# A change to a kernel

A Trainium2 kernel in raw Bass. Each change is traced through the code before it is run; then its result is given, and at the end why.

## The inputs

From the reference program:

~~~python
kernel_name = 'mk_decoder_postln_d2_seqx_r8_daa6f8'
~~~

The reference program's inputs, by name, type and shape:

~~~text
x: float32 [64, 64, 128]
ctx_1024: float32 [64, 64, 128]
mask_BxS2_bk0: bool [64, 64]
L0_attn_Wq: float32 [128, 128]
L0_attn_bq: float32 [128]
L0_attn_Wk: float32 [128, 128]
L0_attn_bk: float32 [128]
L0_attn_Wv: float32 [128, 128]
L0_attn_bv: float32 [128]
L0_attn_Wo: float32 [128, 128]
L0_attn_bo: float32 [128]
L0_attn_rel_bias: float32 [16, 257]
L0_xattn_Wq: float32 [128, 128]
L0_xattn_Wk: float32 [128, 128]
L0_xattn_Wv: float32 [128, 128]
L0_xattn_Wo: float32 [128, 128]
L0_ffn_Ws1: float32 [128, 64]
L0_ffn_Ws2: float32 [64, 128]
L0_ffn_W1: float32 [8, 128, 64]
L0_ffn_W2: float32 [8, 64, 128]
L0_ffn_Wr: float32 [128, 8]
L1_attn_proj_mat: float32 [8, 128]
L1_attn_Wq: float32 [128, 128]
L1_attn_bq: float32 [128]
L1_attn_Wk: float32 [128, 128]
L1_attn_bk: float32 [128]
L1_attn_Wv: float32 [128, 128]
L1_attn_bv: float32 [128]
L1_attn_Wo: float32 [128, 128]
L1_attn_bo: float32 [128]
L1_xattn_g1: float32 [128]
L1_xattn_b1: float32 [128]
L1_xattn_g2: float32 [128]
L1_xattn_b2: float32 [128]
L1_xattn_Wq: float32 [128, 1024]
L1_xattn_Wkv: float32 [128, 2048]
L1_xattn_Wout: float32 [1024, 128]
L1_ffn_norm1_w: float32 [128]
L1_ffn_w1: float32 [512, 128]
L1_ffn_act_scale: float32 [1]
L1_ffn_act_bias: float32 [1]
L1_ffn_norm2_w: float32 [512]
L1_ffn_w2: float32 [128, 512]
~~~

## The kernel

This version passes the check below. Parts that the changes do not touch are left out, as marked.

~~~python
from contextlib import ExitStack
import numpy as np
import concourse.bass as bass
from concourse import mybir
F32 = mybir.dt.float32
BF16 = mybir.dt.bfloat16
I32 = mybir.dt.int32
ALU = mybir.AluOpType
ACT = mybir.ActivationFunctionType
AX = mybir.AxisListType
P = 128
S = 64
B = 64
H = 16
DH = 8
NT = B * S // P
T = 4
G = NT // T
GB = 2 * T
PAIRS = H // 2
# ... lines 21 to 31 left out
def columns(widths):
    at, where = 0, {}
    for name, width in widths.items():
        where[name] = (at, at + width)
        at += width
    return where, at
class Count:
    def __init__(self, i, per):
        self.i, self.per = i, per
    def __call__(self, n):
        assert 1 <= n <= self.per
        return self.i * self.per + n
class Chain:
    def __init__(self, eng, sem, i, per):
        self.eng, self.sem, self.at, self.n = eng, sem, Count(i, per), 0
    def __call__(self, ins):
        self.n += 1
        ins.then_inc(self.sem, 1)
        self.eng.wait_ge(self.sem, self.at(self.n))
class Norm:
    def __init__(self, sb):
        self.sums, self.stats, self.moments = sb("sums", [P, T, P]), sb("stats", [P, T, 6]), sb("mom", [P, T, 2])
def residual_step(nc, c, norm, step, tile, t, branch, x):
    step(nc.vector.tensor_tensor(norm.sums[:, t, :], branch, x, ALU.add))
# ... lines 56 to 63 stand in the diff
    nc.vector.tensor_scalar(c["stream"][:, bass.ds(i * T, T), :], norm.sums[:, :, :], 1.0, None, ALU.mult)
    for t in range(T):
        last = nc.vector.bn_aggr(norm.moments[:, t, :], norm.stats[:, t, :])
    step(last)
    return keep_moments(nc, c, norm, i)
def keep_moments(nc, c, norm, i):
    return nc.vector.tensor_scalar(c["moments"][:, bass.ds(i * T, T), :], norm.moments[:, :, :], 1.0, None, ALU.mult)
def attention_phase(nc, ctx, c, name, cross):
    sb = lambda n, shape, dt=F32: ctx.enter_context(nc.sbuf_tensor(f"{name}_{n}", shape, dt))
    sem = lambda n: c["sem"](f"{name}_{n}")
    w = c["w"]
    k = c["const"]
    stream, moments, rstd, ps = c["stream"], c["moments"], c["rstd"], c["psum"]
    pre = "c_" if cross else "a_"
    scale = float(DH) ** -0.5
    xs = sb("xs", [P, T, P])
    xT = sb("xT", [P, T * P])
    QT = sb("QT", [P, T * P])
    KT = sb("KT", [P, T * P])
    KX = sb("KX", [P, 2, 2, H, S])
    V2 = sb("V2", [P, GB, PAIRS, VW])
    prob = sb("prob", [P, 2, H, S])
    probT = sb("probT", [P, 2, PAIRS, P])
    top = sb("top", [P, 2, H])
    inv = sb("inv", [P, 2, H])
    ao = sb("ao", [P, 2, P])
    aoT = sb("aoT", [P, 2, P])
    norm = Norm(sb)
    if cross:
# ... lines 93 to 101 stand in the diff
            @block.sync
# ... lines 103 to 135 stand in the diff
                                                (cT if cross else xT)[:, b * S:(b + 1) * S], w(pre + "wv"), start=True, stop=True)
                last.then_inc(s["v_ps"], 1)
            def scores(g, t):
                tile = Count(g, T)
                pe.wait_ge(s["kx"], tile(t + 1))
                if t == 0:
                    pe.wait_ge(s["proj_sb"], Count(g, 2)(2))
                elif t == 1:
                    pe.wait_ge(s["v_sb"], Count(g, 1)(1))
                else:
                    pe.wait_ge(s["shifted"], tile(t - 1))
                for half in range(2):
                    for b in range(2):
                        last = nc.tensor.matmul(
                            ps[b * S:(b + 1) * S, 2 * (t % 2) + half, :], QT[:, t * P + b * S:t * P + (b + 1) * S],
                            KX[:, t % 2, b, half * 8:half * 8 + 8, :], start=True, stop=True)
                last.then_inc(s["scores"], 1)
            def turn_probs(g, t):
                pe.wait_ge(s["exped"], Count(g, T)(t + 1))
                if t >= 1:
                    pe.wait_ge(s["pT_sb"], Count(g, T)(t))
                for j in range(PAIRS):
                    last = nc.tensor.transpose(ps[:, 4 + j // 4, (j % 4) * P:(j % 4 + 1) * P],
                                               prob[:, t % 2, 2 * j:2 * j + 2, :], k("ident"))
                last.then_inc(s["pT_ps"], 1)
            def turn_out(g, t):
                pe.wait_ge(s["ao_ready"], Count(g, T)(t + 1))
                nc.tensor.transpose(ps[:, 6, 256:256 + P], ao[:, t % 2, :], k("ident")).then_inc(s["aoT_ps"], 1)
# ... lines 164 to 166 left out
                if t == T - 1:
                    last.then_inc(s["out_ps"], 1)
            def weigh(g, t):
                pe.wait_ge(s["pT_sb"], Count(g, T)(t + 1))
                for j in range(PAIRS):
                    for b in range(2):
                        last = nc.tensor.matmul(ps[b * S:(b + 1) * S, 6, j * VW:(j + 1) * VW],
                                                probT[:, t % 2, j, b * S:(b + 1) * S],
# ... lines 175 to 205 stand in the diff
                main(g, True)
# ... lines 207 to 224 stand in the diff
                                     scale=scale if cross else 1.0).then_inc(s["exped"], 1)
            def turned_probs(g, t):
                act.wait_ge(s["pT_ps"], Count(g, T)(t + 1))
                nc.scalar.copy(probT[:, t % 2, :, :], ps[:, 4:6, :].rearrange("p a (b q) -> p (a b) q", b=4)
                               ).then_inc(s["pT_sb"], 1)
            def turned_out(g, t):
# ... lines 231 to 251 stand in the diff
            main(G - 1, False)
        @block.vector
        def _(dve):
            def stage(g):
                for t in range(T):
                    tile = g * T + t
                    last = nc.vector.tensor_scalar(xs[:, t, :], stream[:, bass.ds(tile, 1), :],
# ... lines 259 to 264 stand in the diff
                else:
# ... lines 266 to 275 stand in the diff
                dve.wait_ge(s["v_ps"], Count(g, 1)(1))
                for q in range(2):
                    for par in range(2):
                        src = ps[par * S:(par + 1) * S, 2 + q, :].rearrange("p (b j e d) -> p b j e d", b=4, e=2, d=DH)[:, :, :, par, :]
                        dst = V2[par * S:(par + 1) * S, 4 * q:4 * q + 4, :, par * DH:(par + 1) * DH]
                        if cross:
                            last = nc.vector.tensor_copy(dst, src)
                        else:
                            bv = w("a_bv")[par * S:(par + 1) * S, :].rearrange("p (j e d) -> p j e d", e=2, d=DH)[:, :, par, :]
                            last = nc.vector.tensor_tensor(dst, src, bv.unsqueeze(1).to_broadcast([S, 4, PAIRS, DH]), ALU.add)
                last.then_inc(s["v_sb"], 1)
            def soften(g, t):
                step = Chain(dve, s["softening"], g * T + t, SOFTENING)
                dve.wait_ge(s["scores"], Count(g, T)(t + 1))
                if t >= 2:
                    dve.wait_ge(s["pT_ps"], Count(g, T)(t - 1))
                sc = ps[:, 2 * (t % 2):2 * (t % 2) + 2, :].rearrange("p a (h q) -> p (a h) q", q=S)
                if not cross:
                    step(nc.vector.tensor_tensor(prob[:, t % 2, :, :], sc, c["relbias"][:, :, :], ALU.add))
                    sc = prob[:, t % 2, :, :]
                step(nc.vector.tensor_reduce(top[:, t % 2, :], sc, AX.X, ALU.max))
                nc.vector.tensor_tensor(prob[:, t % 2, :, :], sc, top[:, t % 2, :].unsqueeze(2).to_broadcast([P, H, S]),
                                        ALU.subtract).then_inc(s["shifted"], 1)
            def divide(g, t):
                dve.wait_ge(s["pv_ps"], Count(g, T)(t + 1))
                pv = ps[:, 6, 0:PAIRS * VW].rearrange("p (j v) -> p j v", v=VW)
                nc.vector.reciprocal(inv[:, t % 2, :].rearrange("p (j e) -> p j e", e=2), pv[:, :, 2 * DH:VW]
                                     ).then_inc(s["inverse"], 1)
                dve.wait_ge(s["inverse"], Count(g, T)(t + 1))
                nc.vector.tensor_tensor(
                    ao[:, t % 2, :].rearrange("p (j e d) -> p j e d", e=2, d=DH),
                    pv[:, :, 0:2 * DH].rearrange("p j (e d) -> p j e d", e=2),
# ... lines 308 to 334 stand in the diff
            soften(0, 0)
            with dve.Fori(0, G - 1) as g:
                main(g, True)
            main(G - 1, False)
# ... lines 339 to 349 stand in the diff
                nc.gpsimd.tensor_tensor(
# ... lines 351 to 364 stand in the diff
def stage_tiles(nc, c, xs, i):
    for t in range(T):
        tile = i * T + t
        last = nc.vector.tensor_scalar(xs[:, t, :], c["stream"][:, bass.ds(tile, 1), :], c["moments"][:, bass.ds(tile, 1), 0],
                                       c["rstd"][:, bass.ds(tile, 1)], ALU.subtract, ALU.mult)
    return last
def experts_phase(nc, ctx, c, name):
    sb = lambda n, shape, dt=F32: ctx.enter_context(nc.sbuf_tensor(f"{name}_{n}", shape, dt))
    s = {n: c["sem"](f"{name}_{n}") for n in (
        "staged xT_ps xT_sb logits_ps pad_zero gap expgap prob up pick relu_done gated hidden down_ps down_sb y_ps "
        "steps tile_done turn_done").split()}
    w, ps = c["w"], c["psum"]
    E, F = 8, 64
    C = E * F // P
    xs, xT, norm = sb("xs", [P, T, P]), sb("xT", [P, T * P]), Norm(sb)
# ... lines 380 to 383 left out
    STEPS = 5 + 2 * T
    with nc.Block() as block:
        @block.tensor
        def _(pe):
            pe.wait_ge(s["pad_zero"], 1)
            with pe.Fori(0, G) as i:
                one, up, down = Count(i, 1), Count(i, C + 1), Count(i, C)
                pe.wait_ge(s["staged"], one(1))
                for t in range(T):
                    last = nc.tensor.transpose(ps[:, 0, t * P:(t + 1) * P], xs[:, t, :], c["const"]("ident"))
                last.then_inc(s["xT_ps"], 1)
                pe.wait_ge(s["xT_sb"], one(1))
# ... lines 396 to 429 left out
                last.then_inc(s["y_ps"], 1)
                pe.wait_ge(s["turn_done"], one(1))
        @block.scalar
        def _(act):
            with act.Fori(0, G) as i:
                one, up, down = Count(i, 1), Count(i, C + 1), Count(i, C)
                act.wait_ge(s["xT_ps"], one(1))
                nc.scalar.copy(xT[:, :], ps[:, 0, :]).then_inc(s["xT_sb"], 1)
# ... lines 438 to 458 left out
                nc.scalar.copy(yT[:, :], ps[:, 6, :]).then_inc(s["down_sb"], 1)
                act.wait_ge(s["turn_done"], one(1))
        @block.vector
        def _(dve):
            nc.vector.memset(hid[:, C, :], 0.0).then_inc(s["pad_zero"], 1)
            with dve.Fori(0, G) as i:
                one, up, down = Count(i, 1), Count(i, C + 1), Count(i, C)
                step = Chain(dve, s["steps"], i, STEPS)
                stage_tiles(nc, c, xs, i).then_inc(s["staged"], 1)
# ... lines 468 to 486 left out
                for t in range(T):
                    if t == 0:
                        dve.wait_ge(s["y_ps"], one(1))
                    residual_step(nc, c, norm, step, i * T + t, t, ps[:, 7, t * P:(t + 1) * P], xs[:, t, :]).then_inc(s["tile_done"], 1)
                dve.wait_ge(s["tile_done"], Count(i, T)(T))
                assert step.n == STEPS, step.n
                keep_moments(nc, c, norm, i).then_inc(s["turn_done"], 1)
                dve.wait_ge(s["turn_done"], one(1))
def fourier_phase(nc, ctx, c, name):
    sb = lambda n, shape, dt=F32: ctx.enter_context(nc.sbuf_tensor(f"{name}_{n}", shape, dt))
    s = {n: c["sem"](f"{name}_{n}") for n in (
        "consts v_zero staged xT_ps xT_sb qkv_ps qk_sb v_sb z_ps reduced wrapped feats kv_ps kv_sb kvT_ps kvT_sb o_ps o_sb "
        "y_ps yT_sb yt_ps steps tile_done turn_done").split()}
    w, ps = c["w"], c["psum"]
# ... lines 501 to 507 left out
    xs, xT, norm = sb("xs", [P, T, P]), sb("xT", [P, T * P]), Norm(sb)
# ... lines 509 to 520 left out
    STEPS = UPG + 2 * T
    with nc.Block() as block:
        @block.tensor
        def _(pe):
            pe.wait_ge(s["consts"], 6)
            with pe.Fori(0, G) as i:
# ... lines 527 to 605 left out
                for par in range(2):
                    for q in range(Q4):
                        if par == 0:
                            pe.wait_ge(s["o_sb"], quarter(q + 1))
                        at = (par * Q4 + q) * P
# ... lines 611 to 613 left out
                last.then_inc(s["y_ps"], 1)
                pe.wait_ge(s["yT_sb"], one(1))
                for t in range(T):
                    last = nc.tensor.transpose(ps[:, 7, t * P:(t + 1) * P], yT[:, t * P:(t + 1) * P], c["const"]("ident"))
                last.then_inc(s["yt_ps"], 1)
                pe.wait_ge(s["turn_done"], one(1))
        @block.scalar
        def _(act):
# ... lines 622 to 625 left out
            with act.Fori(0, G) as i:
                one, per_tile, unit, quarter = Count(i, 1), Count(i, T), Count(i, UPG), Count(i, Q4)
                act.wait_ge(s["xT_ps"], one(1))
                nc.scalar.copy(xT[:, :], ps[:, 6, :]).then_inc(s["xT_sb"], 1)
                act.wait_ge(s["qkv_ps"], one(1))
                nc.scalar.activation(qT[:, :], ps[:, 4, :], ACT.Identity, bias=qb[:, :], scale=turn_scale)
                nc.scalar.activation(kT[:, :], ps[:, 5, :], ACT.Identity, bias=kb[:, :], scale=turn_scale).then_inc(s["qk_sb"], 1)
                def features(n):
# ... lines 634 to 650 left out
                    nc.scalar.activation(cos, view(wrap[:, n % 2, :]), ACT.Sin, bias=half_pi[:, :], scale=-TWO_PI).then_inc(s["feats"], 1)
                for n in range(UPG):
                    features(n)
                    v = n - T * KU
                    if n < T * KU:
                        if n % 2 == 0 and n >= 2:
# ... lines 657 to 660 left out
                            nc.scalar.copy(kvs[:, :, :, :], ps[:, 4:6, :].rearrange("p a (b e m) -> p (a b) e m", b=2, e=2)).then_inc(s["kv_sb"], 1)
                    elif v == 0:
                        act.wait_ge(s["kv_ps"], per_tile(T))
                        act.wait_ge(s["kvT_ps"], per_tile(T - 1))
                        nc.scalar.copy(kvs[:, :, :, :], ps[:, 4:6, :].rearrange("p a (b e m) -> p (a b) e m", b=2, e=2)).then_inc(s["kv_sb"], 1)
                act.wait_ge(s["y_ps"], one(1))
                nc.scalar.activation(yT[:, :].rearrange("p (t b s) -> p b t s", b=2, s=S),
                                     ps[:, 6, :].rearrange("p (b t s) -> p b t s", b=2, s=S), ACT.Identity,
                                     bias=w("f_bo")).then_inc(s["yT_sb"], 1)
                act.wait_ge(s["turn_done"], one(1))
        @block.vector
        def _(dve):
# ... lines 673 to 675 left out
            with dve.Fori(0, G) as i:
                one, per_tile, unit, quarter = Count(i, 1), Count(i, T), Count(i, UPG), Count(i, Q4)
                step = Chain(dve, s["steps"], i, STEPS)
                stage_tiles(nc, c, xs, i).then_inc(s["staged"], 1)
# ... lines 680 to 685 left out
                last.then_inc(s["v_sb"], 1)
# ... lines 687 to 714 left out
                for t in range(T):
                    if t == 0:
                        dve.wait_ge(s["yt_ps"], one(1))
                    residual_step(nc, c, norm, step, i * T + t, t, ps[:, 7, t * P:(t + 1) * P], xs[:, t, :]).then_inc(s["tile_done"], 1)
                dve.wait_ge(s["tile_done"], per_tile(T))
                assert step.n == STEPS, step.n
                keep_moments(nc, c, norm, i).then_inc(s["turn_done"], 1)
                dve.wait_ge(s["turn_done"], one(1))
        @block.gpsimd
        def _(pool):
            nc.gpsimd.tensor_tensor(projX[:, :, :], w("f_proj").unsqueeze(1).to_broadcast([P, H, M]),
                                    c["const"]("headmask").unsqueeze(2).to_broadcast([P, H, M]), ALU.mult).then_inc(s["consts"], 1)
def latents_phase(nc, ctx, c, name):
# ... lines 728 to 734 stand in the diff
    momc = sb("momc", [P, NT, 2])
    rstd2, rstdc = sb("rstd2", [P, NT]), sb("rstdc", [P, NT])
    keep, drop, bias = sb("keep", [P, NT]), sb("drop", [P, NT]), sb("bias", [P, B])
    A, N = sb("A", [P, H, P]), sb("N", [P, H, P])
    ident, ident16 = c["const"]("ident"), c["ident16"]
    ones16, ones32 = sb("ones16", [P, P], BF16), sb("ones32", [P, P])
    with ExitStack() as early:
        load = lambda n, shape, dt=F32: early.enter_context(nc.sbuf_tensor(f"{name}_{n}", shape, dt))
        mats = load("mats", [P, 4, PAIRS, P])
        cs = load("cs", [P, NT, P])
        mask = load("mask", [P, NT + B], mybir.dt.uint8)
        stats, momt = load("stats2", [P, T, 6]), load("momt", [P, T, 2])
        with nc.Block() as block:
            @block.sync
            def _(sp):
                sp.dma_start(mats[:, :, :, :], c["l_mats"]).then_inc(s["mats_in"], 16)
                sp.dma_start(mask[:, :], c["mask"]).then_inc(s["mats_in"], 16)
                sp.dma_start(cs[:, :, :], c["ctx"]).then_inc(s["ctx_in"], 16)
            @block.tensor
            def _(pe):
                pe.wait_ge(s["mats_in"], 32)
                for h in range(H):
# ... lines 757 to 760 left out
                    at = (h % 8 // 2) * P
                    nc.tensor.matmul(ps[:, par, at:at + P], mats[r, 0, h // 2, :], mats[r, 1, h // 2, :], start=True, stop=True)
# ... lines 763 to 766 left out
            def _(act):
                for q in range(2):
                    act.wait_ge(s["ab_ps"], q + 1)
                    for par in range(2):
                        heads = slice(8 * q + par, 8 * q + 8, 2)
                        nc.scalar.activation(A[:, heads, :], ps[:, par, :].rearrange("p (h d) -> p h d", d=P), ACT.Copy,
                                             scale=0.125).then_inc(s["ab_sb"], 1)
                        nc.scalar.copy(N[:, heads, :], ps[:, 2 + par, :].rearrange("p (h d) -> p h d", d=P)).then_inc(s["ab_sb"], 1)
# ... lines 775 to 778 left out
            def _(dve):
# ... lines 780 to 790 left out
                dve.wait_ge(s["ctx_in"], 16)
                with dve.Fori(0, G) as i:
                    step = Chain(dve, s["prep_steps"], i, 2)
# ... lines 794 to 796 left out
                    dve.sem_inc(s["taken"], 1)
# ... lines 798 to 800 left out
                    nc.vector.tensor_scalar(momc[:, bass.ds(i * T, T), :], momt[:, :, :], 1.0, None, ALU.mult).then_inc(s["prep"], 1)
                dve.wait_ge(s["prep"], G + 2)
                nc.vector.tensor_scalar(rstdc[:, :], momc[:, :, 1], LN_EPS, None, ALU.add).then_inc(s["stats2"], 1)
# ... lines 804 to 809 left out
    craw, xs = sb("craw", [P, T, P]), sb("xs", [P, T, P])
    gx = sb("gx", [P, 2, T, P])
    XT, XT16 = sb("XT", [P, GB, 2, S]), sb("XT16", [P, GB, 2 * S], BF16)
    X = sb("X", [P, GB, P])
    th, th16 = sb("th", [P, GB, H, S]), sb("th16", [P, GB, H, S], BF16)
    top, diag = sb("top", [P, 4, PAIRS]), sb("diag", [P, 3, PAIRS, P], BF16)
    prob = sb("prob", [P, 4, 2, 512])
    recip = sb("recip", [P, 2, 512])
    share = sb("share", [P, 2, 2, 2, 512])
# ... lines 819 to 823 left out
    with nc.Block() as block:
        @block.sync
        def _(sp):
            sp.dma_start(craw[:, :, :], c["ctx"][:, 0:T, :]).then_inc(s["ctx_in"], 16)
            with sp.Fori(1, G) as i:
                sp.wait_ge(s["scaled"], i)
                sp.dma_start(craw[:, :, :], c["ctx"][:, bass.ds(i * T, T), :]).then_inc(s["ctx_in"], 16)
        @block.tensor
        def _(pe):
            def heads(g, gathered):
                one, head = Count(g, 1), Count(g, H)
                pe.wait_ge(s["staged"], one(1))
# ... lines 836 to 841 left out
                for h in range(H):
                    if h in BETWEEN and gathered is not None:
                        gather(gathered, BETWEEN[h])
                    if h >= 4:
                        pe.wait_ge(s["th_sb"], head(h - 3))
                    nc.tensor.matmul(ps[:, h % 4, :], A[:, h, :], XT[:, :, 1, :], start=True, stop=True).then_inc(s["th_ps"], 1)
            def keys_back(g):
                for b in range(GB):
                    last = nc.tensor.transpose(ps[:, 4 + b // 4, (b % 4) * P:(b % 4 + 1) * P], XT[:, b, :, :], ident)
                last.then_inc(s["X_ps"], 1)
            def rough(g, b):
                if b == 0:
                    pe.wait_ge(s["th16"], Count(g, H)(H))
                    pe.wait_ge(s["XT16"], Count(g, 1)(1))
                else:
                    pe.wait_ge(s["top"], Count(g, GB)(b))
                for j in range(PAIRS):
                    last = nc.tensor.matmul(ps[:, j // 4, (j % 4) * P:(j % 4 + 1) * P], th16[:, b, 2 * j:2 * j + 2, :],
                                            XT16[:, b, :], start=True, stop=True)
                last.then_inc(s["rough"], 1)
            def scores(g, b):
                batch = Count(g, GB)
                if b >= 1:
                    pe.wait_ge(s["exped"], batch(b))
                for q in range(2):
                    nc.tensor.matmul(ps[:, 2 + q, :], XT[:, b, :, :], th[:, b, 8 * q:8 * q + 8, :], start=True, stop=False)
                pe.wait_ge(s["diag"], batch(b + 1))
                for q in range(2):
                    last = nc.tensor.matmul(ps[:, 2 + q, :], ones16[:, :], diag[:, b % 3, 4 * q:4 * q + 4, :], start=False, stop=True)
                last.then_inc(s["scores"], 1)
            def sums(g, p):
                pe.wait_ge(s["exped"], Count(g, GB)(2 * p + 2))
# ... lines 874 to 880 stand in the diff
                        last = nc.tensor.matmul(ps[at:at + 32, 6 + p % 2, :], ones32[:, 0:32], prob[:, (2 * p + b) % 4, q, :],
                                                start=True, stop=True)
                last.then_inc(s["sums"], 1)
            def gather(g, b):
                if b == 0:
                    pe.wait_ge(s["X_sb"], Count(g, 1)(1))
                else:
                    pe.wait_ge(s["px_sb"], Count(g, GB)(b))
                for q in range(2):
                    last = nc.tensor.matmul(ps[:, 4 + q, :], X[:, b, :], prob[:, b % 4, q, :], start=True, stop=True)
                last.then_inc(s["px_ps"], 1)
            def start(g):
                keys_back(g)
                rough(g, 0)
                rough(g, 1)
            def main(g):
                for b in range(GB):
                    scores(g, b)
                    if b + 2 < GB:
                        rough(g, b + 2)
                    if b % 2 == 1:
                        sums(g, b // 2)
                    if b >= LAG:
                        gather(g, b - LAG)
            def combine(g):
                pe.wait_ge(s["px_sb"], Count(g, GB)(GB))
                for h in range(H):
                    last = nc.tensor.matmul(ps[:, 6, :], N[:, h, :], px[:, h, :, :], start=(h == 0), stop=(h == H - 1))
                last.then_inc(s["y_ps"], 1)
            def finish(g):
                pe.wait_ge(s["yT_sb"], Count(g, 1)(1))
                for t in range(T):
                    last = nc.tensor.transpose(ps[:, 7, t * P:(t + 1) * P], yT[:, t * P:(t + 1) * P], ident)
                last.then_inc(s["yt_ps"], 1)
# ... lines 915 to 928 left out
        def _(act):
            def heads(g):
# ... lines 931 to 933 left out
                nc.scalar.copy(XT[:, :, 0, :], ps[:, 1, :].rearrange("p (b s) -> p b s", s=S)).then_inc(s["XT_sb"], 1)
                for h in range(H):
                    act.wait_ge(s["th_ps"], head(h + 1))
                    nc.scalar.copy(th[:, :, h, :], ps[:, h % 4, :].rearrange("p (b s) -> p b s", s=S)).then_inc(s["th_sb"], 1)
                    if h == 0:
                        act.wait_ge(s["XT_sb"], one(1))
                        nc.scalar.copy(XT16[:, :, :], XT[:, :, :, :].rearrange("p b a s -> p b (a s)")).then_inc(s["XT16"], 1)
            def main(g):
                batch = Count(g, GB)
                for b in range(GB):
                    act.wait_ge(s["scores"], batch(b + 1))
                    if b >= 4:
                        act.wait_ge(s["px_ps"], batch(b - 3))
                    nc.scalar.activation(prob[:, b % 4, :, :], ps[:, 2:4, :], ACT.Exp,
                                         bias=bias_now[:, b:b + 1]).then_inc(s["exped"], 1)
            def finish(g):
                act.wait_ge(s["y_ps"], Count(g, 1)(1))
                nc.scalar.copy(yT[:, :], ps[:, 6, :]).then_inc(s["yT_sb"], 1)
# ... lines 952 to 959 left out
        def _(dve):
            def prepare(g, after):
                if after is not None:
                    dve.wait_ge(s["latT_ps"], after)
                dve.wait_ge(s["ctx_in"], 16 * g + 32)
                for t in range(T):
                    tile = g * T + t
                    nc.vector.tensor_scalar(lat[:, t, :], c["stream"][:, bass.ds(tile, 1), :], c["moments"][:, bass.ds(tile, 1), 0],
                                            rstd2[:, bass.ds(tile, 1)], ALU.subtract, ALU.mult)
                    nc.vector.tensor_scalar(xs[:, t, :], c["stream"][:, bass.ds(tile, 1), :], c["moments"][:, bass.ds(tile, 1), 0],
                                            c["rstd"][:, bass.ds(tile, 1)], ALU.subtract, ALU.mult)
# ... lines 971 to 976 left out
                nc.vector.tensor_scalar(c["stream"][:, bass.ds(g * T, T), :], xs[:, :, :], 1.0, None, ALU.mult)
            def heads(g, gathered):
                head = Count(g, H)
                for h in range(H):
                    if h in BETWEEN and gathered is not None:
                        divide(gathered, BETWEEN[h])
                    dve.wait_ge(s["th_sb"], head(h + 1))
                    nc.vector.tensor_copy(th16[:, :, h, :], th[:, :, h, :]).then_inc(s["th16"], 1)
            def divide(g, b):
                batch = Count(g, GB)
                dve.wait_ge(s["px_ps"], batch(b + 1))
                dve.wait_ge(s["share"], Count(g, 2 * GB)(2 * b + 2))
                nc.vector.tensor_tensor(px[:, :, b, :], ps[:, 4:6, :].rearrange("p a (h s) -> p (a h) s", s=S),
                                        share[:, (b // 2) % 2, b % 2, :, :].rearrange("p a (h s) -> p (a h) s", s=S),
                                        ALU.mult).then_inc(s["px_sb"], 1)
            def row_tops(g, b):
                dve.wait_ge(s["rough"], Count(g, GB)(b + 1))
                nc.vector.tensor_reduce(top[:, b % 4, :], ps[:, 0:2, :].rearrange("p a (j n) -> p (a j) n", n=P), AX.X, ALU.max,
                                        negate=True).then_inc(s["top"], 1)
            def invert(g, p):
                dve.wait_ge(s["sums"], Count(g, BP)(p + 1))
                if p >= 2:
                    dve.wait_ge(s["share"], Count(g, 2 * GB)(4 * p - 4))
                nc.vector.reciprocal(recip[:, p % 2, :], ps[:, 6 + p % 2, :]).then_inc(s["recip"], 1)
# ... lines 1001 to 1005 left out
            def main(g, prepare_next):
                for b in range(GB):
                    if b + 2 < GB:
                        row_tops(g, b + 2)
                    if b % 2 == 1:
                        invert(g, b // 2)
                    if b >= LAG:
                        divide(g, b - LAG)
# ... lines 1014 to 1024 stand in the diff
            start(0)
            with dve.Fori(0, G - 1) as g:
                main(g, True)
                dve.wait_ge(s["exped"], Count(g, GB)(GB))
                nc.vector.tensor_scalar(bias_now[:, :], bias[:, bass.ds((g + 1) * GB, GB)], 1.0, None, ALU.mult)
                heads(g + 1, g)
                start(g + 1)
                finish(g)
# ... lines 1033 to 1037 left out
        def _(pool):
            wide = lambda a: a.unsqueeze(1).to_broadcast([P, T, P])
            group = lambda a, g: a[:, bass.ds(g * T, T)].unsqueeze(2).to_broadcast([P, T, P])
            def prepare(g, part):
# ... lines 1042 to 1044 left out
                elif part == 1:
                    nc.gpsimd.tensor_tensor(gx[:, 1, :, :], cx[:, :, :], wide(w("l_g1")), ALU.mult).then_inc(s["prep0"], 1)
                elif part == 2:
                    pool.wait_ge(s["prep0"], Count(g, 1)(1))
                    nc.gpsimd.tensor_tensor(lat[:, :, :], gx[:, 0, :, :], wide(w("l_b2")), ALU.add)
                elif part == 3:
                    nc.gpsimd.tensor_tensor(cx[:, :, :], gx[:, 1, :, :], wide(w("l_b1")), ALU.add).then_inc(s["prep1"], 1)
                elif part == 4:
                    pool.wait_ge(s["prep1"], Count(g, 1)(1))
                    nc.gpsimd.tensor_tensor(gx[:, 0, :, :], cx[:, :, :], group(keep, g), ALU.mult)
                elif part == 5:
                    nc.gpsimd.tensor_tensor(gx[:, 1, :, :], lat[:, :, :], group(drop, g), ALU.mult).then_inc(s["prep2"], 1)
                elif part == 6:
                    pool.wait_ge(s["prep2"], Count(g, 1)(1))
                    nc.gpsimd.tensor_tensor(cx[:, :, :], gx[:, 0, :, :], gx[:, 1, :, :], ALU.add).then_inc(s["staged"], 1)
            def shift(g, b):
                pool.wait_ge(s["top"], Count(g, GB)(b + 1))
                if b >= 3:
                    pool.wait_ge(s["scores"], Count(g, GB)(b - 2))
                nc.gpsimd.tensor_tensor(diag[:, b % 3, :, :], ident16[:, :].unsqueeze(1).to_broadcast([P, PAIRS, P]),
                                        top[:, b % 4, :].unsqueeze(2).to_broadcast([P, PAIRS, P]), ALU.mult).then_inc(s["diag"], 1)
            def spread(g, p):
                pool.wait_ge(s["recip"], Count(g, BP)(p + 1))
                if p >= 2:
                    pool.wait_ge(s["px_sb"], Count(g, GB)(2 * p - 2))
                pool.sem_inc(s["taken"], 1)
                for n in range(4):
                    nc.gpsimd.partition_broadcast(share[:, p % 2, n // 2, n % 2, :], recip[32 * n:32 * n + 1, p % 2, :], P
                                                  ).then_inc(s["share"], 1)
                    pool.wait_ge(s["share"], Count(g, 2 * GB)(4 * p + n + 1))
                    pool.sem_inc(s["taken"], 1)
# ... lines 1076 to 1093 left out
def bitlinear_phase(nc, ctx, c, name):
    sb = lambda n, shape, dt=F32: ctx.enter_context(nc.sbuf_tensor(f"{name}_{n}", shape, dt))
    s = {n: c["sem"](f"{name}_{n}") for n in (
        "mags mag_ps quant ws_ready staged ss1 root1 x_ready x_ps x_sb h_ps r_sb h_sb g_sb ss2 root2 q_ready q_ps q_sb y_ps "
        "tile_done turn_done steps wsteps taken out1").split()}
    w, ps = c["w"], c["psum"]
# ... lines 1100 to 1103 left out
    xs, norm = sb("xs", [P, T, P]), Norm(sb)
# ... lines 1105 to 1114 left out
    EARLY, STEPS = 4, 2 * (3 + 6) + 3 * T
# ... lines 1116 to 1125 left out
    with nc.Block() as block:
        def down(pe, per_tile, t):
# ... lines 1128 to 1131 left out
            if t == T - 1:
                last.then_inc(s["y_ps"], 1)
# ... lines 1134 to 1190 left out
        def _(dve):
# ... lines 1192 to 1206 left out
            with dve.Fori(0, G) as i:
                one, per_tile = Count(i, 1), Count(i, T)
                step = Chain(dve, s["steps"], i, STEPS)
                wide = lambda a, n: a.unsqueeze(2).to_broadcast([P, T, n])
                stage_tiles(nc, c, xs, i).then_inc(s["staged"], 1)
# ... lines 1212 to 1233 left out
    var_ready = c["sem"](f"{name}_var_ready")
    root_ready = c["sem"](f"{name}_root_ready")
# ... lines 1236 to 1247 left out
    normed = c["sem"]("normed")
    stored = c["sem"]("stored")
# ... lines 1250 to 1255 left out
                nc.vector.tensor_scalar(y[:, bass.ds(i, 1), :], c["stream"][:, bass.ds(i, 1), :], c["moments"][:, bass.ds(i, 1), 0],
                                        c["rstd"][:, bass.ds(i, 1)], ALU.subtract, ALU.mult).then_inc(normed, 1)
# ... lines 1258 to 1263 left out
def build(nc, ins, out, upto=6, start=0):
# ... lines 1265 to 1267 left out
    with ExitStack() as ctx:
        sb = lambda n, shape, dt=F32: ctx.enter_context(nc.sbuf_tensor(n, shape, dt))
        late, const = sb("late_weights", [P, n_w - n_early]), sb("const", [P, n_c])
        def weight(n):
            lo, hi = where_w[n]
            return early[:, lo:hi] if hi <= n_early else late[:, lo - n_early:hi - n_early]
        taken = []
        def semaphore(n):
            taken.append(nc.alloc_semaphore(name=n))
# ... lines 1277 to 1281 left out
        c = {
            "sem": semaphore,
            "w": weight, "const": lambda n: const[:, slice(*where_c[n])],
            "stream": sb("stream", [P, NT, P]), "moments": sb("moments", [P, NT, 2]), "rstd": sb("rstd", [P, NT]),
            "bq_scaled": sb("bq_scaled", [P, 1]), "ident16": sb("ident16", [P, P], BF16),
            "psum": ctx.enter_context(nc.psum_tensor("psum", [P, 8, 512], F32)),
# ... lines 1288 to 1385 left out
~~~

## The check

Each version is built for the chip and then run in the instruction-level simulator with its race detector on. The run must end, and the outputs must be finite and agree with the reference within bounds. A version can fail by a data race, a semaphore race, a deadlock, NaN or inf, wrong values, a read of memory that it has not written, or a refusal by the build. The simulator fills memory that was never written with NaN and refuses most reads of bytes that still belong to an earlier tile.

## Change 1, to the kernel above

~~~diff
--- before.py
+++ after.py
@@ -56,8 +56,9 @@
     step(nc.vector.bn_stats(norm.stats[:, t, :], norm.sums[:, t, :]))
     nc.vector.tensor_scalar(c["stream"][:, bass.ds(tile, 1), :], norm.sums[:, t, :], 1.0, None, ALU.mult)
     return nc.vector.bn_aggr(norm.moments[:, t, :], norm.stats[:, t, :])
-def residual_group(nc, c, norm, step, i, branch, x):
-    step(nc.vector.tensor_tensor(norm.sums[:, :, :], branch, x, ALU.add))
+def residual_group(nc, c, norm, step, i, branch, x, branch_read):
+    nc.vector.tensor_tensor(norm.sums[:, :, :], branch, x, ALU.add).then_inc(branch_read, 1)
+    step.eng.wait_ge(branch_read, step.at.i + 1)
     for t in range(T):
         last = nc.vector.bn_stats(norm.stats[:, t, :], norm.sums[:, t, :])
     step(last)
@@ -93,9 +94,16 @@
         cs = sb("cs", [P, T, P])
         cT = sb("cT", [P, T * P])
         ropes = sb("ropes", [P, 4, T * P])
-    names = ("staged xT_ps xT_sb proj_ps proj_sb v_ps v_sb kx scores softening shifted exped pT_ps pT_sb pv_ps inverse "
+    ahead_of = sb("ahead_of", [P, 4 if cross else 2, T * P])
+    if cross:
+        PIECES = [None, None, ("c_wq", xT), ("c_wk", cT), ("c_wqr", xT), ("c_wkr", cT)]
+        SLOT = {2: 0, 4: 1, 3: 2, 5: 3}
+    else:
+        PIECES = [None, ("a_wk", xT), ("a_wq", xT)]
+    PN = len(PIECES)
+    names = ("staged piece_ps piece_sb proj_sb v_ps v_sb kx scores softening shifted exped pT_ps pT_sb pv_ps inverse out_read "
              "ao_ready aoT_ps aoT_sb out_ps steps v_zero v_ones").split()
-    s = {n: sem(n) for n in names + ("ctx_in cT_sb cT_ps roped".split() if cross else [])}
+    s = {n: sem(n) for n in names + ("ctx_in roped ctx_read".split() if cross else [])}
     SOFTENING = 1 if cross else 2
     with nc.Block() as block:
         if cross:
@@ -103,33 +111,27 @@
             def _(sp):
                 sp.dma_start(cs[:, :, :], c["ctx"][:, 0:T, :]).then_inc(s["ctx_in"], 16)
                 with sp.Fori(1, G) as i:
-                    sp.wait_ge(s["cT_ps"], i)
+                    sp.wait_ge(s["ctx_read"], i)
                     sp.dma_start(cs[:, :, :], c["ctx"][:, bass.ds(i * T, T), :]).then_inc(s["ctx_in"], 16)
         @block.tensor
         def _(pe):
-            def columns_of(g):
-                pe.wait_ge(s["staged"], Count(g, 1)(1))
-                for t in range(T):
-                    last = nc.tensor.transpose(ps[:, 0, t * P:(t + 1) * P], xs[:, t, :], k("ident"))
-                last.then_inc(s["xT_ps"], 1)
-                if cross:
-                    pe.wait_ge(s["ctx_in"], Count(g, 16)(16))
+            def piece(g, n):
+                if n == 0:
+                    pe.wait_ge(s["staged"], Count(g, 1)(1))
+                else:
+                    pe.wait_ge(s["piece_sb"], Count(g, PN)(n))
+                if PIECES[n] is None:
+                    if n == 1:
+                        pe.wait_ge(s["ctx_in"], Count(g, 16)(16))
                     for t in range(T):
-                        last = nc.tensor.transpose(ps[:, 1, t * P:(t + 1) * P], cs[:, t, :], k("ident"))
-                    last.then_inc(s["cT_ps"], 1)
-            def project_in(g):
-                pe.wait_ge(s["xT_sb"], Count(g, 1)(1))
-                if cross:
-                    pe.wait_ge(s["cT_sb"], Count(g, 1)(1))
-                    for bank, (weight, columns) in enumerate((("c_wq", xT), ("c_wqr", xT), ("c_wk", cT), ("c_wkr", cT))):
-                        last = nc.tensor.matmul(ps[:, bank, :], w(weight), columns[:, :], start=True, stop=True)
+                        last = nc.tensor.transpose(ps[:, 7, t * P:(t + 1) * P], (xs if n == 0 else cs)[:, t, :], k("ident"))
+                    last.then_inc(s["piece_ps"], 1)
+                    if n == 1:
+                        pe.sem_inc(s["ctx_read"], 1)
                 else:
-                    nc.tensor.matmul(ps[:, 1, :], w("a_wq"), xT[:, :], start=True, stop=True)
-                    last = nc.tensor.matmul(ps[:, 0, :], w("a_wk"), xT[:, :], start=True, stop=True)
-                last.then_inc(s["proj_ps"], 1)
+                    weight, columns = PIECES[n]
+                    nc.tensor.matmul(ps[:, 7, :], w(weight), columns[:, :], start=True, stop=True).then_inc(s["piece_ps"], 1)
             def values(g):
-                if cross:
-                    pe.wait_ge(s["roped"], Count(g, 1)(1))
                 for b in range(GB):
                     for par in range(2):
                         last = nc.tensor.matmul(ps[par * S:(par + 1) * S, 2 + b // 4, (b % 4) * P:(b % 4 + 1) * P],
@@ -175,31 +177,35 @@
                                                 V2[:, 2 * t + b, j, :], start=True, stop=True)
                 last.then_inc(s["pv_ps"], 1)
             def main(g, ahead):
+                def ahead_piece(n):
+                    if ahead and n < PN:
+                        piece(g + 1, n)
                 for t in range(T):
                     if t + 1 < T:
                         scores(g, t + 1)
-                    if t == T - 1 and ahead:
+                    elif ahead:
                         pe.wait_ge(s["shifted"], Count(g, T)(T - 1))
-                        columns_of(g + 1)
+                        scores(g + 1, 0)
+                    ahead_piece(3 * t if t < 2 else PN)
                     turn_probs(g, t)
-                    if t == T - 1 and ahead:
-                        project_in(g + 1)
+                    ahead_piece(3 * t + 1 if t < 2 else PN)
                     if t >= 1:
                         turn_out(g, t - 1)
-                    if t == T - 1 and ahead and not cross:
-                        values(g + 1)
+                    ahead_piece(3 * t + 2 if t < 2 else PN)
+                    if t == 1 and ahead:
+                        pe.wait_ge(s["piece_sb"], Count(g + 1, PN)(PN))
                     if t >= 1:
                         project_out(g, t - 1)
                     weigh(g, t)
-                if ahead and cross:
+                if ahead:
                     values(g + 1)
                 turn_out(g, T - 1)
                 project_out(g, T - 1)
                 if ahead:
-                    scores(g + 1, 0)
+                    pe.wait_ge(s["out_read"], Count(g, 1)(1))
             pe.wait_ge(s["v_ones"], 1)
-            columns_of(0)
-            project_in(0)
+            for n in range(PN):
+                piece(0, n)
             values(0)
             scores(0, 0)
             with pe.Fori(0, G - 1) as g:
@@ -207,18 +213,25 @@
             main(G - 1, False)
         @block.scalar
         def _(act):
-            def columns_of(g):
-                act.wait_ge(s["xT_ps"], Count(g, 1)(1))
-                nc.scalar.copy(xT[:, :], ps[:, 0, :]).then_inc(s["xT_sb"], 1)
-                if cross:
-                    act.wait_ge(s["cT_ps"], Count(g, 1)(1))
-                    nc.scalar.copy(cT[:, :], ps[:, 1, :]).then_inc(s["cT_sb"], 1)
-            def project_in(g):
-                if not cross:
-                    act.wait_ge(s["proj_ps"], Count(g, 1)(1))
-                    nc.scalar.activation(KT[:, :], ps[:, 0, :], ACT.Identity, bias=w("a_bk")).then_inc(s["proj_sb"], 1)
-                    nc.scalar.activation(QT[:, :], ps[:, 1, :], ACT.Identity, bias=c["bq_scaled"][:, :],
-                                         scale=scale).then_inc(s["proj_sb"], 1)
+            def piece(g, n):
+                act.wait_ge(s["piece_ps"], Count(g, PN)(n + 1))
+                if PIECES[n] is None:
+                    nc.scalar.copy((xT if n == 0 else cT)[:, :], ps[:, 7, :]).then_inc(s["piece_sb"], 1)
+                elif cross:
+                    nc.scalar.copy(ahead_of[:, SLOT[n], :], ps[:, 7, :]).then_inc(s["piece_sb"], 1)
+                elif n == 1:
+                    nc.scalar.activation(ahead_of[:, 0, :], ps[:, 7, :], ACT.Identity, bias=w("a_bk")).then_inc(s["piece_sb"], 1)
+                else:
+                    nc.scalar.activation(ahead_of[:, 1, :], ps[:, 7, :], ACT.Identity, bias=c["bq_scaled"][:, :],
+                                         scale=scale).then_inc(s["piece_sb"], 1)
+            def take_over(g, first):
+                act.wait_ge(s["piece_sb"], Count(g, PN)(PN))
+                if not first:
+                    act.wait_ge(s["kx"], Count(g - 1, T)(T))
+                nc.scalar.copy(KT[:, :], ahead_of[:, 0, :]).then_inc(s["proj_sb"], 1)
+                if not first:
+                    act.wait_ge(s["scores"], Count(g - 1, T)(T))
+                nc.scalar.copy(QT[:, :], ahead_of[:, 1, :]).then_inc(s["proj_sb"], 1)
             def exponent(g, t):
                 act.wait_ge(s["shifted"], Count(g, T)(t + 1))
                 nc.scalar.activation(prob[:, t % 2, :, :], prob[:, t % 2, :, :], ACT.Exp,
@@ -231,21 +244,27 @@
                 act.wait_ge(s["aoT_ps"], Count(g, T)(t + 1))
                 nc.scalar.copy(aoT[:, t % 2, :], ps[:, 6, 256:256 + P]).then_inc(s["aoT_sb"], 1)
             def main(g, ahead):
-                for t in range(T):
-                    if t == T - 1 and ahead:
-                        columns_of(g + 1)
+                def ahead_piece(n):
+                    if ahead and n < PN:
+                        piece(g + 1, n)
+                for t in range(T):
+                    ahead_piece(3 * t if t < 2 else PN)
                     turned_probs(g, t)
-                    if t == T - 1 and ahead:
-                        project_in(g + 1)
+                    ahead_piece(3 * t + 1 if t < 2 else PN)
                     if t >= 1:
                         turned_out(g, t - 1)
                     if t + 1 < T:
                         exponent(g, t + 1)
-                turned_out(g, T - 1)
+                    ahead_piece(3 * t + 2 if t < 2 else PN)
+                    if t == T - 2 and ahead and not cross:
+                        take_over(g + 1, False)
                 if ahead:
                     exponent(g + 1, 0)
-            columns_of(0)
-            project_in(0)
+                turned_out(g, T - 1)
+            for n in range(PN):
+                piece(0, n)
+            if not cross:
+                take_over(0, True)
             exponent(0, 0)
             with act.Fori(0, G - 1) as g:
                 main(g, True)
@@ -259,6 +278,7 @@
                                                    moments[:, bass.ds(tile, 1), 0], rstd[:, bass.ds(tile, 1)],
                                                    ALU.subtract, ALU.mult)
                 last.then_inc(s["staged"], 1)
+            def keep_staged(g):
                 dve.wait_ge(s["staged"], Count(g, 1)(1))
                 if cross:
                     nc.vector.tensor_scalar(stream[:, bass.ds(g * T, T), :], xs[:, :, :], 1.0, None, ALU.mult)
@@ -266,10 +286,10 @@
                     nc.vector.tensor_tensor(stream[:, bass.ds(g * T, T), :], xs[:, :, :],
                                             w("a_bo").unsqueeze(1).to_broadcast([P, T, P]), ALU.add)
             def rope(g):
-                dve.wait_ge(s["proj_ps"], Count(g, 1)(1))
+                dve.wait_ge(s["piece_sb"], Count(g, PN)(PN))
                 for n, tab in enumerate(("cos", "sin", "cos", "sin")):
                     last = nc.vector.tensor_tensor(
-                        ropes[:, n, :].rearrange("p (b s) -> p b s", s=S), ps[:, n, :].rearrange("p (b s) -> p b s", s=S),
+                        ropes[:, n, :].rearrange("p (b s) -> p b s", s=S), ahead_of[:, n, :].rearrange("p (b s) -> p b s", s=S),
                         k(tab).unsqueeze(1).to_broadcast([P, GB, S]), ALU.mult)
                 last.then_inc(s["roped"], 1)
             def values(g):
@@ -308,27 +328,30 @@
                     inv[:, t % 2, :].rearrange("p (j e) -> p j e", e=2).unsqueeze(3).to_broadcast([P, PAIRS, 2, DH]),
                     ALU.mult).then_inc(s["ao_ready"], 1)
             def main(g, ahead):
+                if ahead:
+                    stage(g + 1)
                 for t in range(T):
                     if t + 1 < T:
                         soften(g, t + 1)
-                    if t == T - 1 and ahead and cross:
+                    elif ahead:
+                        soften(g + 1, 0)
+                    if t == 0 and ahead:
+                        keep_staged(g + 1)
+                    if t == 1 and ahead and cross:
                         rope(g + 1)
                     divide(g, t)
-                    if t == 0 and ahead:
-                        stage(g + 1)
                 if ahead:
                     values(g + 1)
                 dve.wait_ge(s["out_ps"], Count(g, 1)(1))
                 residual_group(nc, c, norm, Chain(dve, s["steps"], g, 3), g, ps[:, 7, :].rearrange("p (t d) -> p t d", d=P),
-                               stream[:, bass.ds(g * T, T), :])
-                if ahead:
-                    soften(g + 1, 0)
+                               stream[:, bass.ds(g * T, T), :], s["out_read"])
             nc.vector.memset(V2[:, :, :, :], 0.0).then_inc(s["v_zero"], 1)
             dve.wait_ge(s["v_zero"], 1)
             nc.vector.memset(V2[0:S, :, :, 2 * DH:2 * DH + 1], 1.0)
             nc.vector.memset(V2[S:P, :, :, 2 * DH + 1:VW], 1.0).then_inc(s["v_ones"], 1)
             dve.wait_ge(s["v_ones"], 1)
             stage(0)
+            keep_staged(0)
             if cross:
                 rope(0)
             values(0)
@@ -339,11 +362,10 @@
         @block.gpsimd
         def _(pool):
             def keys(g, t):
+                if t == 0 and cross:
+                    pool.wait_ge(s["roped"], Count(g, 1)(1))
+                    nc.gpsimd.tensor_tensor(KT[:, :], ropes[:, 2, :], ropes[:, 3, :], ALU.add).then_inc(s["proj_sb"], 1)
                 if t == 0:
-                    if cross:
-                        pool.wait_ge(s["roped"], Count(g, 1)(1))
-                        nc.gpsimd.tensor_tensor(KT[:, :], ropes[:, 2, :], ropes[:, 3, :], ALU.add).then_inc(s["proj_sb"], 1)
-                        nc.gpsimd.tensor_tensor(QT[:, :], ropes[:, 0, :], ropes[:, 1, :], ALU.add).then_inc(s["proj_sb"], 1)
                     pool.wait_ge(s["proj_sb"], Count(g, 2)(1))
                 if t >= 2:
                     pool.wait_ge(s["scores"], Count(g, T)(t - 1))
@@ -351,14 +373,19 @@
                     KX[:, t % 2, :, :, :],
                     KT[:, t * P:(t + 1) * P].rearrange("p (b s) -> p b s", s=S).unsqueeze(2).to_broadcast([P, 2, H, S]),
                     k("headmask").unsqueeze(1).unsqueeze(3).to_broadcast([P, 2, H, S]), ALU.mult).then_inc(s["kx"], 1)
+            def queries(g):
+                if cross:
+                    nc.gpsimd.tensor_tensor(QT[:, :], ropes[:, 0, :], ropes[:, 1, :], ALU.add).then_inc(s["proj_sb"], 1)
             def main(g, ahead):
                 for t in range(1, T):
                     keys(g, t)
                 if ahead:
-                    if cross:
-                        pool.wait_ge(s["scores"], Count(g, T)(T))
+                    pool.wait_ge(s["scores"], Count(g, T)(T - 1))
                     keys(g + 1, 0)
+                    pool.wait_ge(s["scores"], Count(g, T)(T))
+                    queries(g + 1)
             keys(0, 0)
+            queries(0)
             with pool.Fori(0, G - 1) as g:
                 main(g, True)
             main(G - 1, False)
@@ -728,7 +755,7 @@
     sb = lambda n, shape, dt=F32: ctx.enter_context(nc.sbuf_tensor(f"{name}_{n}", shape, dt))
     s = {n: c["sem"](f"{name}_{n}") for n in (
         "mats_in ab_ps ab_sb stats2 root2 ctx_in prep prep_steps consts staged scaled latT_ps latT_sb ctxT_ps XT_sb X_ps X_sb "
-        "th_ps th_sb th16 rough top diag scores exped sums share px_ps px_sb recip y_ps yT_sb yt_ps steps out_read prep0 prep1 prep2 taken XT16").split()}
+        "th_ps th_sb th16 rough top diag scores exped sums share px_ps px_sb recip y_ps yT_sb yt_ps steps out_read bank_free prep0 prep1 prep2 taken XT16").split()}
     w, ps = c["w"], c["psum"]
     norm = Norm(sb)
     lat, cx = sb("lat", [P, T, P]), sb("cx", [P, T, P])
@@ -874,7 +901,7 @@
                 if p >= 2:
                     pe.wait_ge(s["recip"], Count(g, BP)(p - 1))
                 if p == 1:
-                    pe.wait_ge(s["out_read"], Count(g, 1)(1))
+                    pe.wait_ge(s["bank_free"], Count(g, 1)(1))
                 for b in range(2):
                     for q in range(2):
                         at = 32 * (2 * b + q)
@@ -1014,11 +1041,12 @@
                     if b == 0 and prepare_next:
                         prepare(g + 1, Count(g, 1)(1))
             def finish(g):
-                step = Chain(dve, s["steps"], g, 3)
+                step = Chain(dve, s["steps"], g, 2)
                 dve.wait_ge(s["yt_ps"], Count(g, 1)(1))
                 residual_group(nc, c, norm, step, g, ps[:, 7, :].rearrange("p (t d) -> p t d", d=P),
-                               c["stream"][:, bass.ds(g * T, T), :]).then_inc(s["out_read"], 1)
-            dve.sem_inc(s["out_read"], 1)
+                               c["stream"][:, bass.ds(g * T, T), :], s["out_read"])
+                dve.sem_inc(s["bank_free"], 1)
+            dve.sem_inc(s["bank_free"], 1)
             prepare(0, None)
             nc.vector.tensor_scalar(bias_now[:, :], bias[:, 0:GB], 1.0, None, ALU.mult)
             heads(0, None)
~~~

### Trace

1. The hunks, in order.
- `residual_group`: takes `branch_read`. The add increments it instead of going through `step`, and is followed by a wait for `step.at.i + 1`.
- Attention setup: adds `ahead_of`, `PIECES`, `SLOT`, `PN`, and the semaphores piece_ps, piece_sb, out_read, ctx_read.
- SP: reloads `cs` on ctx_read.
- PE: `piece` works in bank 7; `values` no longer waits for roped; `main` interleaves pieces and issues scores(g+1,0) at t=3.
- ACT: `piece` and `take_over`; exponent(g+1,0) now precedes turned_out(g,3).
- DVE: `stage` and `keep_staged` split; rope reads `ahead_of`; soften(g+1,0) moves to t=3; `residual_group` gets `s["out_read"]`.
- Pool: KT and QT are split into `keys` and `queries`.
- Latents: new semaphore bank_free, Chain per 3 becomes 2, out_read becomes the branch-read semaphore.

2. `residual_group` by hand. Before the change it made three calls of `step`: the add, the last bn_stats and the last bn_aggr. Now the add is `nc.vector.tensor_tensor(...).then_inc(branch_read, 1)`. Two calls remain: `step(last)` after bn_stats, and `step(last)` after bn_aggr. The hunk covers lines 56 to 63 and the listing continues directly, so nothing is hidden there. `step.eng` and `step.at.i` exist in Chain and Count. At g=0 the wait on branch_read is 1, at g=7 it is 8, with one increment per group, so that wait can be met.

3. Do the callers agree with two calls? Latents builds `Chain(dve, s["steps"], g, 2)`: g=0 waits for 1 and 2; g=1 waits for 3 and 4, with 3 and 4 increments made. That is consistent. In attention the context line still reads `Chain(dve, s["steps"], g, 3)`. Chain waits for `self.i * self.per + n`.
- g=0: increments reach 1 and 2; waits are for 1 and 2. Passes.
- g=1: the bn_stats step brings the semaphore to 3; the wait is for 3*1+1 = 4.
Does anything else increment attention's `steps`? `soften` uses `s["softening"]`; reciprocal uses inverse; ACT, PE and Pool have no line on `steps`. The semaphore is made per phase name. DVE issues nothing past its own wait, so the value stays 3 and DVE stops for ever inside the second trip of `dve.Fori(0, G - 1)`. NT = 4096/128 = 32 and G = 8, so that trip exists. No assertion catches it: `assert 1 <= n <= self.per` holds for 1 and 2 with per=3, and attention has no `assert step.n ==`.

4. Does something break earlier, in g=0? First bank 7. PE piece(1,n) for self attention runs n=0,1,2 at t=0. Each later piece waits for the previous piece_sb. At t=1 `pe.wait_ge(s["piece_sb"], Count(g + 1, PN)(PN))` comes before project_out(0,0). For cross, n=3,4,5 fall at t=1, before that same wait. The next group's pieces wait behind out_read. Bank 7 is handed over cleanly.

5. Score banks. scores(1,0) writes banks 0 and 1, last read by soften(0,2); the wait on shifted for T-1 = 3 covers this. values(1) writes banks 2 and 3 after weigh(0,3), whose pT_sb(4) descends from exped(4) and shifted(4). The DVE read of those banks is covered in turn by the v_sb wait before scores(1,1).

6. KT and QT in self attention. `take_over(1, False)` sits at t=2 on ACT and waits for kx 4 and scores 4. Pool keys(0,3) needs scores 2. PE issues scores(0,3) at t=2 before turn_probs(0,2), needing shifted 2. No cycle. QT is overwritten only after scores(0,3) completes. `ahead_of` is copied on ACT, and proj_sb counts 1 then 2 from one engine.
Is the same-engine read of `ahead_of` covered at the copies? `act.wait_ge(s["piece_sb"], Count(g, PN)(PN))` gives the completion wait.

7. prob slot 0 at soften(1,0): the last reader is turn_probs(0,2). DVE has passed divide(0,2), which waits for pv_ps 3, and PE issues weigh(0,2) after those transposes. V2 is rewritten after divide(0,3), hence after pv_ps 4. Stage(1) rewrites xs after v_ps(0), which follows the transposes of group 0. ACT exponent(1,0) before turned_out(0,3) needs scores(1,0), which PE issues before turn_out(0,3). Group 0 thus proceeds.

8. Cross only: `pe.sem_inc(s["ctx_read"], 1)` follows transposes with no wait for their completion. The Trainium skill's PSUM page says a sequencer-only increment waits for dispatch, not completion. SP then reloads `cs`, so a transpose of `cs` can overlap the DMA write. This is a possible data race, in the cross phase alone. How the printed builder lowers `sem_inc` is not shown, and the phase order lies in left-out lines of `build`. If self attention runs first, as is usual for a decoder, its stall at g=1 is met first. In latents the corresponding `dve.sem_inc(s["bank_free"], 1)` comes after the out_read wait inside `residual_group`, which closes the read of bank 7.

9. Remaining cross lines. rope(1) reads `ahead_of` after piece_sb PN; Pool writes KT after roped, and `queries(1)` writes QT after scores T. KX slot 0 is rewritten after scores 3, that is after t=2. PSUM has no Pool access in any of these. Each operand stays in SBUF.

10. Weighing. The mismatch of two increments per group against a period of three is certain on every schedule: DVE waits for 4 with the semaphore at 3 in group 1, and the other engines then starve behind out_read and shifted. The ctx_read increment is a possible race restricted to cross attention. The forecast is a hang in the second group of the first attention phase.

Verdict before the run: it deadlocks (chance of passing: 3 in 100).

### Result

The version deadlocked.

~~~text
DeadlockException: Deadlock detected!
simulate(): machine quiescent with 19 timeline(s) still parked — deadlock:
  core 0 I-136: parked on SemWait { wait: SyncWait { sync_type: semaphore, id: 101, ant_name: Some("a_staged"), wait_mode: sem_ge_reg, wait_value: None, wait_reg: Some("PE_tmp_133") }, receive_overhead_ns: 29 }
  core 0 I-494: parked on SemWait { wait: SyncWait { sync_type: semaphore, id: 102, ant_name: Some("a_piece_ps"), wait_mode: sem_ge_reg, wait_value: None, wait_reg: Some("Activation_tmp_491") }, receive_overhead_ns: 8 }
  core 0 I-5348: parked on SemWait { wait: SyncWait { sync_type: semaphore, id: 108, ant_name: Some("a_scores"), wait_mode: sem_ge_reg, wait_value: None, wait_reg: Some("Pool_tmp_866") }, receive_overhead_ns: 8 }
  core 0 I-778: parked on SemWait { wait: SyncWait { sync_type: semaphore, id: 121, ant_name: Some("a_steps"), wait_mode: sem_ge_reg, wait_value: None, wait_reg: Some("DVE_tmp_775") }, receive_overhead_ns: 7 }
[cut]
~~~

## Trying a fix

Step 3 found it: DVE's I-778 on `a_steps` is the wait for 4 at value 3, since attention keeps `Chain(dve, s["steps"], g, 3)`; a period of 2 matches. PE, Activation and Pool starve; the list is cut. Step 8's early `ctx_read` increment is mended behind `piece_sb`.

~~~diff
--- before.py
+++ after.py
@@ -121,4 +121,6 @@
                 else:
                     pe.wait_ge(s["piece_sb"], Count(g, PN)(n))
+                if cross and n == 2:
+                    pe.sem_inc(s["ctx_read"], 1)
                 if PIECES[n] is None:
                     if n == 1:
@@ -127,6 +129,4 @@
                         last = nc.tensor.transpose(ps[:, 7, t * P:(t + 1) * P], (xs if n == 0 else cs)[:, t, :], k("ident"))
                     last.then_inc(s["piece_ps"], 1)
-                    if n == 1:
-                        pe.sem_inc(s["ctx_read"], 1)
                 else:
                     weight, columns = PIECES[n]
@@ -344,5 +344,5 @@
                     values(g + 1)
                 dve.wait_ge(s["out_ps"], Count(g, 1)(1))
-                residual_group(nc, c, norm, Chain(dve, s["steps"], g, 3), g, ps[:, 7, :].rearrange("p (t d) -> p t d", d=P),
+                residual_group(nc, c, norm, Chain(dve, s["steps"], g, 2), g, ps[:, 7, :].rearrange("p (t d) -> p t d", d=P),
                                stream[:, bass.ds(g * T, T), :], s["out_read"])
             nc.vector.memset(V2[:, :, :, :], 0.0).then_inc(s["v_zero"], 1)
~~~

With period 2, group g waits for 2g+1 and 2g+2, exactly the increments made. The `ctx_read` increment still comes once per group, now after `piece_sb` has shown that ACT saw the transposes of `cs` complete, so SP cannot overwrite them. No memory is added and no new wait arises. The remaining risk is an ordering fault in later groups or in the cross and latents phases, which the stall hid; their printed handovers look closed. Chance of passing: 83 in 100.

The patched version failed with a data race.

~~~text
RaceCondition: Single-core race (core 0)
WRITE(c_KT) without proper synchronization with prior op READ(c_KT) which is Pool instruction #43, but this WRITE is only synchronized with Pool instructions through #42.
Prior Instruction I-1761 :  PL TensorTensor wait:S[c_scores]>=R[Pool_tmp_1758] out=[dt.float32@c_KX_set+2048:[[4096, 128], [1, 2048]]] in=[dt.float32@c_KT_set+384:[[512, 128], [64, 2], [0, 16], [1, 64]], dt.float32@const_set+128:[[272, 128], [0, 2], [1, 16], [0, 64]]] op=AluOpType.mult  update:S[c_kx]++1
Current Instruction I-1768 :  PL TensorTensor wait:S[c_roped]>=R[Pool_tmp_1765] out=[dt.float32@c_KT_set:[[512, 128], [1, 512]]] in=[dt.float32@c_ropes_set+1024:[[2048, 128], [1, 512]], dt.float32@c_ropes_set+1536:[[2048, 128], [1, 512]]] op=AluOpType.add  update:S[c_proj_sb]++1
~~~

### A second try, on top of the first

The first try's cause was right: the deadlock is gone and a race that it hid shows in cross attention. Pool's I-1761 is the `KX` build of `keys(g, 3)`, which reads `c_KT` from column 384; I-1768 is the `KT` add of `keys(g + 1, 0)`, which rewrites all of `c_KT`. The old wait for `scores` T implied `kx` T, as PE's last scores wait for it. The change lowered that wait to `Count(g, T)(T - 1)`, which implies only `kx` T - 1: Pool's read #43 is left out, sync reaching #42. The roped wait gives nothing later. Pool program order is no completion wait. The repair must supply completion of `keys(g, 3)`: a wait on `kx` for T in cross does, while keeping the earlier scores wait. ACT's `take_over` already has it.

~~~diff
--- before.py
+++ after.py
@@ -382,4 +382,6 @@
                 if ahead:
                     pool.wait_ge(s["scores"], Count(g, T)(T - 1))
+                    if cross:
+                        pool.wait_ge(s["kx"], Count(g, T)(T))
                     keys(g + 1, 0)
                     pool.wait_ge(s["scores"], Count(g, T)(T))
~~~

`keys(g, 3)` brings `kx` to 4g+4 before Pool reaches the new wait, and it needs only scores T - 2, so no cycle arises. All four reads of `KT` are then complete before the add. `QT` keeps its wait for scores T, and `ropes` is rewritten only after both adds reached PE through `proj_sb`. What remains is the rest of the cross loop and latents, where `bank_free` is new; their counts agree by hand. Chance of passing: 84 in 100.

The patched version passed the check.

The pass confirms the period of 2 and, for cross attention, the `kx` wait; the patched version was not run on a chip. The patch cures both faults and keeps the change's early `scores` wait. It gives up letting Pool's `KT` add start before `keys(g, 3)` completes, in cross only. The second try wrote that `keys(g, 3)` brings `kx` to 4g+4 before Pool reaches the new wait: the instruction is only issued before the wait, and the increment comes when it completes, which is what the wait is for. Its hand count for the rest of cross and latents rests in part on left-out lines. The moved `ctx_read` increment was never tested alone, so no run proves that its old place was a fault.

## Why change 1 failed

Two rules decide. From the code of `Chain`, the increments made per group must equal `per`; in the passing kernel the add was a third `step`, so period 3 was right. From the race message, a rewrite on Pool has to follow a wait that covers Pool's own last read, or an explicit drain; there the wait for all T `scores` gave that through PE. A chip would hang at the first fault as well, since the wait there can never be met.

The trace in hindsight. The forecast before the run was right, and step 3 decided it. One claim in step 10 is false: "starve behind out_read and shifted". The add of group 1 has already raised `out_read` to 2, so PE passes that wait and enters group 2, where it parks on `a_staged` in piece(3,0); ACT parks on `a_piece_ps` and Pool on `a_scores`. The phase order in step 8 rested on left-out lines; the first message, with its `a_` names, settles that self attention stops first. Step 8's possible fault, ctx_read, was not reached in that run, and the first try moved it before cross attention ran, so it stays unproven. Step 9 looked at the rewrite of `KX` slot 0 and of `QT`, but for `KT` it named only the roped wait and missed the read by keys(g,3). The second run showed that gap as a race in cross attention, and the patched version closes it with the `kx` wait.

To carry over. When a shared helper makes fewer calls of a counted chain, compare the increments per trip with the declared period at every caller, starting with the second trip, since trip 0 passes with a period that is too large. When a wait is lowered by one, list everything that the higher count implied, reads by the waiting engine itself included.
